# A change to a kernel

A Trainium2 kernel in raw Bass. Each change is traced through the code before it is run; then its result is given, and at the end why.

## The inputs

From the reference program:

~~~python
kernel_name = 'mk_adj_resnorm_d1_adj_r2_a086b0'
_drawn_inputs = setup_inputs
def setup_inputs(seed: int=0):
    np.random.seed(seed)
    _w = jnp.asarray
    def _rec_inputs():
        import jax
        import jax.numpy as jnp
        _gk = jax.random.key(seed)
        x = -0.0005963 + 1.001 * jax.random.normal(jax.random.fold_in(_gk, 1), (2048, 256), jnp.float32)
        _a = jax.random.bernoulli(jax.random.fold_in(_gk, 2), 0.00195312, (2048, 2048))
        _a = jnp.logical_or(_a, jnp.swapaxes(_a, -1, -2))
        _a = jnp.logical_or(_a, jnp.eye(2048, dtype=bool))
        _af = _a.astype(jnp.float32)
        adj = _af
        return (x, adj)
    x, adj = _rec_inputs()
    def _L0_gnn_setup():
        import jax, jax.numpy as jnp
        import numpy as np
        N = 3072
        D_IN = 256
        D_OUT = 256
        DENSITY = 0.005
        key = jax.random.key(seed)
        ks = jax.random.split(key, 12)
        x = jax.random.normal(ks[0], (N, D_IN), dtype=jnp.float32)
        adj_a = (jax.random.uniform(ks[1], (N, N)) < DENSITY).astype(jnp.float32)
        adj_b = (jax.random.uniform(ks[2], (N, N)) < DENSITY).astype(jnp.float32)
        W_sa = jax.random.normal(ks[3], (D_IN, D_OUT), dtype=jnp.float32) * (1.414 / np.sqrt(D_IN + D_OUT))
        a_sa = jax.random.normal(ks[4], (1, 2 * D_OUT), dtype=jnp.float32) * (1.414 / np.sqrt(1 + 2 * D_OUT))
        stdv = 1.0 / np.sqrt(D_OUT)
        W_gcnb = jax.random.uniform(ks[5], (D_IN, D_OUT), minval=-stdv, maxval=stdv, dtype=jnp.float32)
        b_gcnb = jax.random.uniform(ks[6], (D_OUT,), minval=-stdv, maxval=stdv, dtype=jnp.float32)
        s = 1.0 / np.sqrt(2 * D_IN)
        Wa = jax.random.uniform(ks[7], (1, 2 * D_IN), minval=-s, maxval=s, dtype=jnp.float32)
        ba = jax.random.uniform(ks[8], (1,), minval=-s, maxval=s, dtype=jnp.float32)
        Wb = jax.random.uniform(ks[9], (1, 2 * D_IN), minval=-s, maxval=s, dtype=jnp.float32)
        bb = jax.random.uniform(ks[10], (1,), minval=-s, maxval=s, dtype=jnp.float32)
        return {'x': x, 'adj_a': adj_a, 'adj_b': adj_b, 'W_sa': W_sa, 'a_sa': a_sa, 'W_gcnb': W_gcnb, 'b_gcnb': b_gcnb, 'Wa': Wa, 'ba': ba, 'Wb': Wb, 'bb': bb}
    _L0_gnn_all = _L0_gnn_setup()
    _L0_gnn_in = {k: v for k, v in _L0_gnn_all.items() if k in ('W_sa', 'a_sa', 'W_gcnb', 'b_gcnb', 'Wa', 'ba', 'Wb', 'bb')}
    del _L0_gnn_all
    return {'x': x, 'adj': adj, 'L0_gnn_W_sa': _L0_gnn_in['W_sa'], 'L0_gnn_a_sa': _L0_gnn_in['a_sa'], 'L0_gnn_W_gcnb': _L0_gnn_in['W_gcnb'], 'L0_gnn_b_gcnb': _L0_gnn_in['b_gcnb'], 'L0_gnn_Wa': _L0_gnn_in['Wa'], 'L0_gnn_ba': _L0_gnn_in['ba'], 'L0_gnn_Wb': _L0_gnn_in['Wb'], 'L0_gnn_bb': _L0_gnn_in['bb']}
def setup_inputs(seed=0):
    import zlib
    import numpy as np
    out = dict(_drawn_inputs(seed))
    spreads = {}
    factors = {'L0_gnn_a_sa': 2.97, 'L0_gnn_b_gcnb': 8.0, 'L0_gnn_Wa': 2.918}
    for name, (base, spread) in spreads.items():
        noise = np.random.default_rng([zlib.crc32(name.encode()), seed]).standard_normal(out[name].shape)
        drawn = base * np.exp(spread * noise) if base else spread * noise
        out[name] = jnp.asarray(drawn.astype(out[name].dtype))
    for name, factor in factors.items():
        out[name] = (out[name] * factor).astype(out[name].dtype)
    return out
~~~

## The kernel

This version passes the check below.

~~~python
from contextlib import ExitStack
import concourse.bass as bass
from concourse import mybir
P = 128
ALU = mybir.AluOpType
ACT = mybir.ActivationFunctionType
F32 = mybir.dt.float32
F32R = mybir.dt.float32r
BF16 = mybir.dt.bfloat16
SLOPE = 0.01
EPS_ATTN = 1e-5
EPS_NORM = 1e-5
def gnn_layer(nc, x, adj, W_sa, a_sa, W_gcnb, b_gcnb, Wa, ba, Wb, bb, out):
    N, D = x.shape
    TILES = N // P
    KC = D // P
    QB = 4
    QPT = TILES // QB
    QUADS = TILES * QPT
    GT = 2
    QPG = GT * QPT
    GROUPS = TILES // GT
    ROWS = 4
    ADJ_IN, ADJ_TURNED, ADJ_T = 3, 3, 6
    FULL, E = 2, 4
    PRO = 4
    FIRST = PRO
    HEAD = 4
    LAST = TILES - 1
    WARM = (7, 1, 1)
    PAIRS = TILES // 2
    LINE = 16
    C_LR = D
    C_G = D + LINE
    C_NBR = C_G + D
    C_OWN = C_NBR + 2
    WC = 2 * (D + LINE)
    G_COLS, E_COLS = D + 4, D + 2
    FW = 2 * D + LINE
    LO_PASS = slice(0, D)
    HI_PASS_G = slice(D, 2 * D + 4)
    HI_PASS_E = slice(D, 2 * D + 2)
    FEAT = slice(0, D)
    SMALL_HI = slice(D, D + 2)
    SMALL_LO = slice(D + 2, D + 4)
    SCALE_HI, SCALE_LO = 2 * D, 2 * D + 1
    with ExitStack() as ctx:
        def sb(name, shape, dt=F32):
            return ctx.enter_context(nc.sbuf_tensor(name, shape, dt))
        def psum(name):
            return ctx.enter_context(nc.psum_tensor(name, [P, 512], F32))
        def sem(name):
            return ctx.enter_context(nc.semaphore(name))
        ident = sb("ident", [P, P])
        w_raw = sb("w_raw", [P, KC, WC])
        w_hi = sb("w_hi", [P, KC, WC], F32R)
        w_lo = sb("w_lo", [P, KC, WC], F32R)
        gate_rows = sb("gate_rows", [4 * KC, P])
        bias_row = sb("bias_row", [P, D])
        x_in = sb("x_in", [P, PAIRS, 2, D])
        score_n99 = sb("score_n99", [P, TILES, 2])
        small_g = sb("small_g", [P, TILES, 4])
        node_scale = sb("node_scale", [P, TILES, 1])
        row_eps = sb("row_eps", [P, TILES])
        sl_row = sb("sl_row", [P, N])
        sl_tiles = sb("sl_tiles", [TILES, P])
        sl_dram = nc.dram_tensor("sl_dram", [TILES, P], F32, kind="Internal").ap()
        h = sb("h", [P, TILES, FW], F32R)
        y = sb("y", [P, TILES, FW], F32R)
        adj_in = sb("adj_in", [P, ADJ_IN, N], BF16)
        adj_turned = sb("adj_turned", [P, ADJ_TURNED, TILES, P], BF16)
        expo = sb("expo", [P, 2, TILES, GT * P])
        adjT = sb("adjT", [P, ADJ_T, QB * P], F32R)
        e_full = sb("e_full", [P, FULL, QB * P])
        e_hi = sb("e_hi", [P, E, QB * P], F32R)
        e_lo = sb("e_lo", [P, E, QB * P], F32R)
        a_spread = expo[:, 1, 0:2].rearrange("p k i -> p (k i)")
        xT_hi = e_hi[:, 2:4].rearrange("p e (t d) -> p (e t) d", d=D)
        xT_lo = e_lo[:, 2:4].rearrange("p e (t d) -> p (e t) d", d=D)
        row = sb("row", [P, ROWS, D])
        gates = sb("gates", [P, 2, 4])
        stats = sb("stats", [P, 2, 6])
        moments = sb("moments", [P, ROWS, 2])
        rstd = sb("rstd", [P, 2, 1])
        norm_consts = sb("norm_consts", [P, 2])
        gate_bias = sb("gate_bias", [P, 2])
        tr = [psum(f"tr{i}") for i in range(4)]
        acc_e = [psum(f"acc_e{i}") for i in range(2)]
        acc_g = [psum(f"acc_g{i}") for i in range(2)]
        def bank_g(t):
            return acc_e[t % 2] if 2 <= t < HEAD else acc_g[t % 2]
        def bank_e(t):
            return acc_g[t % 2] if t < 2 else acc_e[t % 2]
        w_sa_in = sem("w_sa_in")
        w_gcnb_in = sem("w_gcnb_in")
        gate_rows_in = sem("gate_rows_in")
        a_in = sem("a_in")
        biases_in = sem("biases_in")
        x_loaded = [sem(f"x_loaded{i}") for i in range(PAIRS)]
        adj_loaded = [sem(f"adj_loaded{i}") for i in range(ADJ_IN)]
        turned = [sem(f"turned{i}") for i in range(ADJ_TURNED)]
        stored = [sem(f"stored{i}") for i in range(ROWS)]
        ident_zero = sem("ident_zero")
        ident_ready = sem("ident_ready")
        nbr_lo_ready = sem("nbr_lo_ready")
        small_g_ready = sem("small_g_ready")
        gate_cols_tr = sem("gate_cols_tr")
        warm_ready = sem("warm_ready")
        score_w = sem("score_w")
        w_sa_hi = sem("w_sa_hi")
        w_sa_lo = sem("w_sa_lo")
        w_gcnb_hi = sem("w_gcnb_hi")
        w_gcnb_lo = sem("w_gcnb_lo")
        small_hi = sem("small_hi")
        score_w_lo = sem("score_w_lo")
        gate_w_lo = sem("gate_w_lo")
        xT_tr = sem("xT_tr")
        xT_hi_ready = sem("xT_hi_ready")
        xT_lo_ready = sem("xT_lo_ready")
        proj_e_done = sem("proj_e_done")
        proj_g_done = sem("proj_g_done")
        node_scale_ready = sem("node_scale_ready")
        h_hi_ready = sem("h_hi_ready")
        h_lo_ready = sem("h_lo_ready")
        scale_col_hi = sem("scale_col_hi")
        scale_col_lo = sem("scale_col_lo")
        y_hi_ready = sem("y_hi_ready")
        y_lo_ready = sem("y_lo_ready")
        sl_tr = sem("sl_tr")
        sl_spread = sem("sl_spread")
        sl_tiles_tr = sem("sl_tiles_tr")
        sl_tiles_ready = sem("sl_tiles_ready")
        sl_in_dram = sem("sl_in_dram")
        sl_loaded = sem("sl_loaded")
        cols_ready = sem("cols_ready")
        row_scale_exp = sem("row_scale_exp")
        expo_ready = sem("expo_ready")
        adjT_ready = [sem(f"adjT_ready{i}") for i in range(2)]
        e_ready = sem("e_ready")
        e_hi_ready = sem("e_hi_ready")
        e_lo_ready = sem("e_lo_ready")
        adj_mm_done = sem("adj_mm_done")
        mm_done = sem("mm_done")
        last_mm_done = sem("last_mm_done")
        logit_part = sem("logit_part")
        logit_ready = sem("logit_ready")
        den_part = sem("den_part")
        den_ready = sem("den_ready")
        gate_tanh = sem("gate_tanh")
        den_inv_ready = sem("den_inv_ready")
        gate_ready = sem("gate_ready")
        coef_ready = sem("coef_ready")
        g_scaled = sem("g_scaled")
        bias_added = sem("bias_added")
        z_part = sem("z_part")
        z_ready = sem("z_ready")
        z_tanh = sem("z_tanh")
        y_ready = sem("y_ready")
        stats_ready = sem("stats_ready")
        mom_ready = sem("mom_ready")
        norm_consts_ready = sem("norm_consts_ready")
        var_ready = sem("var_ready")
        rstd_ready = sem("rstd_ready")
        out_ready = sem("out_ready")
        x_pairs = x.rearrange("(n s p) d -> n p s d", s=2, p=P)
        adj_rows = adj.rearrange("(t p) j -> t p j", p=P)
        out_rows = out.rearrange("(t p) d -> t p d", p=P)
        LOADED = 16
        BIASES = 3 * LOADED
        SPREAD, SPREAD_AT = 2, HEAD
        sl_banks = [tr[1], tr[2]]
        block = ctx.enter_context(nc.Block())
        def node_tiles():
            return range(HEAD, TILES - 2)
        @block.sync
        def _(sp):
            nc.sync.dma_start(x_in[:, 0], x_pairs[0]).then_inc(x_loaded[0], 16)
            nc.sync.dma_start(gate_rows[0:2 * KC, :],
                              Wa.rearrange("o (c p) -> (o c) p", p=P)).then_inc(gate_rows_in, 16)
            nc.sync.dma_start(gate_rows[2 * KC:4 * KC, :],
                              Wb.rearrange("o (c p) -> (o c) p", p=P)).then_inc(gate_rows_in, 16)
            nc.sync.dma_start(a_spread, a_sa.partition_broadcast(P)).then_inc(a_in, 16)
            for n in range(1, PAIRS):
                if n >= 2:
                    sp.wait_ge(x_loaded[n - 2], LOADED)
                nc.sync.dma_start(x_in[:, n], x_pairs[n]).then_inc(x_loaded[n], 16)
            nc.sync.dma_start(bias_row[:], b_gcnb.partition_broadcast(P)).then_inc(biases_in, 16)
            nc.sync.dma_start(gate_bias[:, 0:1], ba.partition_broadcast(P)).then_inc(biases_in, 16)
            nc.sync.dma_start(gate_bias[:, 1:2], bb.partition_broadcast(P)).then_inc(biases_in, 16)
            def turn_adj(t):
                sp.wait_ge(adj_loaded[t % ADJ_IN], LOADED * (t // ADJ_IN + 1))
                if t >= ADJ_TURNED:
                    for parity in range(2):
                        sp.wait_ge(adjT_ready[parity], QPT // 2 * (t - ADJ_TURNED + 1))
                nc.sync.dma_start_transpose(adj_turned[:, t % ADJ_TURNED],
                                            adj_in[:, t % ADJ_IN]).then_inc(turned[t % ADJ_TURNED], 16)
            def store_row(t):
                sp.wait_ge(out_ready, t + 1)
                nc.sync.dma_start(out_rows[t], row[:, t % ROWS]).then_inc(stored[t % ROWS], 16)
            for t in range(2 * ADJ_TURNED):
                turn_adj(t)
            for t in range(TILES):
                store_row(t)
                if t + 2 * ADJ_TURNED < TILES:
                    turn_adj(t + 2 * ADJ_TURNED)
            for s in range(ROWS):
                sp.wait_ge(stored[s], LOADED * (TILES // ROWS))
        @block.gpsimd
        def _(pool):
            nc.gpsimd.memset(ident[:], 0.0).then_inc(ident_zero, 1)
            pool.wait_ge(ident_zero, 1)
            nc.gpsimd.affine_select(out=ident[:], in_=ident[:], compare_op=ALU.not_equal, fill=1.0, base=0,
                                    pattern=[[-1, P]], channel_multiplier=1).then_inc(ident_ready, 1)
            nc.gpsimd.memset(norm_consts[:, 0:1], EPS_NORM).then_inc(norm_consts_ready, 1)
            nc.gpsimd.memset(norm_consts[:, 1:2], -0.5).then_inc(norm_consts_ready, 1)
            pool.wait_ge(norm_consts_ready, 2)
            def load_adj(t):
                if t >= ADJ_IN:
                    pool.wait_ge(turned[t % ADJ_TURNED], LOADED * (t // ADJ_TURNED))
                nc.gpsimd.dma_start(adj_in[:, t % ADJ_IN], adj_rows[t]).then_inc(adj_loaded[t % ADJ_IN], 16)
            def deviation(t):
                pool.wait_ge(mom_ready, t + 1)
                nc.gpsimd.tensor_tensor(rstd[:, t % 2], moments[:, t % ROWS, 1:2], norm_consts[:, 0:1],
                                        ALU.add).then_inc(var_ready, 1)
                pool.wait_ge(var_ready, t + 1)
                nc.gpsimd.tensor_tensor(rstd[:, t % 2], rstd[:, t % 2], norm_consts[:, 1:2],
                                        ALU.pow).then_inc(rstd_ready, 1)
            def normalise(t):
                deviation(t)
                pool.wait_ge(rstd_ready, t + 1)
                nc.gpsimd.tensor_scalar(row[:, t % ROWS], row[:, t % ROWS], moments[:, t % ROWS, 0:1], rstd[:, t % 2],
                                        ALU.subtract, ALU.mult).then_inc(out_ready, 1)
            pool.wait_ge(w_gcnb_hi, 1)
            nc.gpsimd.tensor_tensor(w_lo[:, :, C_G:C_G + D], w_raw[:, :, C_G:C_G + D],
                                    w_hi[:, :, C_G:C_G + D].bitcast(F32), ALU.subtract).then_inc(w_gcnb_lo, 1)
            pool.wait_ge(w_sa_hi, 1)
            nc.gpsimd.tensor_tensor(w_lo[:, :, 0:D], w_raw[:, :, 0:D], w_hi[:, :, 0:D].bitcast(F32),
                                    ALU.subtract).then_inc(w_sa_lo, 1)
            for t, pair in ((0, 2), (1, 4)):
                pool.wait_ge(x_loaded[pair], LOADED)
                load_adj(t)
            for t in range(2, 2 * ADJ_IN):
                load_adj(t)
            pool.wait_ge(sl_tiles_ready, 1)
            nc.gpsimd.dma_start(sl_dram, sl_tiles[:]).then_inc(sl_in_dram, 16)
            pool.wait_ge(sl_in_dram, LOADED)
            rest = slice(SPREAD * GT * P, N)
            nc.gpsimd.dma_start(sl_row[:, rest],
                                sl_dram.rearrange("t p -> (t p)")[rest].partition_broadcast(P)).then_inc(sl_loaded, 16)
            for t in range(LAST):
                if t + 2 * ADJ_IN < TILES:
                    load_adj(t + 2 * ADJ_IN)
                normalise(t)
            deviation(LAST)
        @block.tensor
        def _(pe):
            def transpose_x(t):
                if t % 2 == 0:
                    pe.wait_ge(x_loaded[t // 2], LOADED)
                if t >= PRO:
                    pe.wait_ge(xT_lo_ready, t - PRO + 1)
                if t == SPREAD_AT + 5:
                    pe.wait_ge(sl_spread, 1)
                for k in range(KC):
                    last = nc.tensor.transpose(tr[t % PRO][:, k * P:(k + 1) * P],
                                               x_in[:, t // 2, t % 2, k * P:(k + 1) * P], ident[:])
                last.then_inc(xT_tr, 1)
            def project_g(t):
                begin_g(t)
                end_g(t)
            def begin_g(t):
                pe.wait_ge(xT_hi_ready, t + 1)
                if HEAD <= t < HEAD + 2:
                    pe.wait_ge(h_lo_ready, t - HEAD + 1)
                if t >= HEAD:
                    pe.wait_ge(y_lo_ready, t - 1)
                if t == 0:
                    pe.wait_ge(w_gcnb_hi, 1)
                    pe.wait_ge(small_hi, 1)
                multiply_hi(bank_g(t), xT_hi, t, C_G, G_COLS, True)
                pe.wait_ge(xT_lo_ready, t + 1)
                multiply_hi(bank_g(t), xT_lo, t, C_G, G_COLS, False)
            def end_g(t):
                if t == 0:
                    pe.wait_ge(w_gcnb_lo, 1)
                    pe.wait_ge(gate_w_lo, 1)
                multiply_lo(bank_g(t), t, C_G, G_COLS).then_inc(proj_g_done, 1)
            def project_e(t):
                if t < HEAD:
                    pe.wait_ge(y_lo_ready, t + 1)
                else:
                    pe.wait_ge(h_lo_ready, t - 1)
                if t == 0:
                    pe.wait_ge(w_sa_hi, 1)
                    pe.wait_ge(small_hi, 2)
                multiply_hi(bank_e(t), xT_hi, t, 0, E_COLS, True)
                multiply_hi(bank_e(t), xT_lo, t, 0, E_COLS, False)
                if t == 0:
                    pe.wait_ge(w_sa_lo, 1)
                    pe.wait_ge(score_w_lo, 1)
                multiply_lo(bank_e(t), t, 0, E_COLS).then_inc(proj_e_done, 1)
            def multiply_hi(ps, xt, t, col, cols, first):
                for k in range(KC):
                    nc.tensor.matmul(ps[:, 0:cols], xt[:, t % PRO, k * P:(k + 1) * P], w_hi[:, k, col:col + cols],
                                     start=(first and k == 0), stop=False)
            def multiply_lo(ps, t, col, cols):
                for k in range(KC):
                    last = nc.tensor.matmul(ps[:, 0:cols], xT_hi[:, t % PRO, k * P:(k + 1) * P],
                                            w_lo[:, k, col:col + cols], start=False, stop=(k == KC - 1))
                return last
            def keep_busy(count):
                for _ in range(count):
                    nc.tensor.matmul(acc_g[1][:], e_hi[:, 0, 0:P], e_hi[:, 0, 0:4 * P], start=True, stop=True)
            pe.wait_ge(warm_ready, 1)
            keep_busy(WARM[0])
            pe.wait_ge(ident_ready, 1)
            transpose_x(0)
            keep_busy(WARM[1])
            transpose_x(1)
            pe.wait_ge(gate_rows_in, 2 * LOADED)
            nc.tensor.transpose(tr[3][:, 0:4 * KC], gate_rows[:], ident[0:4 * KC, 0:4 * KC]).then_inc(gate_cols_tr, 1)
            keep_busy(WARM[2])
            begin_g(0)
            begin_g(1)
            transpose_x(2)
            end_g(0)
            pe.wait_ge(gate_w_lo, 1)
            transpose_x(3)
            end_g(1)
            project_g(2)
            project_g(3)
            project_e(0)
            transpose_x(4)
            project_e(1)
            transpose_x(5)
            project_e(2)
            project_e(3)
            def spread_sl(grp):
                for k in range(GT):
                    last = nc.tensor.transpose(sl_banks[grp][:, k * P:(k + 1) * P],
                                               score_n99[:, GT * grp + k, 0:1].broadcast_to([P, P]), ident[:])
                last.then_inc(sl_tr, 1)
            def node_tile(t):
                transpose_x(t + 2)
                project_g(t)
                if t == SPREAD_AT:
                    pe.wait_ge(h_lo_ready, GT)
                    pe.wait_ge(xT_lo_ready, t + 2)
                    spread_sl(0)
                project_e(t)
            for t in node_tiles():
                node_tile(t)
            def multiply_adj(n):
                tile, q = n // QPT, n % QPT
                ps_g = acc_g[tile % 2]
                if q == 0 and tile >= 2:
                    pe.wait_ge(g_scaled, tile - 1)
                pe.wait_ge(adjT_ready[n % 2], n // 2 + 1)
                for b in range(QB):
                    j = q * QB + b
                    blk = adjT[:, n % ADJ_T, b * P:(b + 1) * P]
                    if j == TILES - 1:
                        nc.tensor.matmul(ps_g[:, FEAT], blk, y[:, j, LO_PASS], start=False, stop=False,
                                         skip_group_check=True)
                    last = nc.tensor.matmul(ps_g[:, 0:D + 4], blk, y[:, j, HI_PASS_G], start=(j == 0),
                                            stop=(j == TILES - 1))
                    if j < TILES - 1:
                        last = nc.tensor.matmul(ps_g[:, FEAT], blk, y[:, j, LO_PASS], start=False, stop=False,
                                                skip_group_check=True)
                last.then_inc(adj_mm_done, 1)
            def multiply_e(n):
                tile, q = n // QPT, n % QPT
                ps_e = acc_e[tile % 2]
                if q == 0 and tile >= 2:
                    pe.wait_ge(z_ready, tile - 1)
                pe.wait_ge(e_hi_ready, n + 1)
                for b in range(QB):
                    j = q * QB + b
                    blk = e_hi[:, n % E, b * P:(b + 1) * P]
                    nc.tensor.matmul(ps_e[:, 0:D + 2], blk, h[:, j, HI_PASS_E], start=(j == 0), stop=False)
                    if tile < LAST:
                        nc.tensor.matmul(ps_e[:, FEAT], blk, h[:, j, LO_PASS], start=False, stop=False,
                                         skip_group_check=True)
                pe.wait_ge(e_lo_ready, n + 1)
                for b in range(QB):
                    j = q * QB + b
                    last = nc.tensor.matmul(ps_e[:, 0:D + 2], e_lo[:, n % E, b * P:(b + 1) * P], h[:, j, HI_PASS_E],
                                            start=False, stop=(j == TILES - 1))
                last.then_inc(mm_done, 1)
            def multiply_e_rest(n):
                q = n % QPT
                for b in range(QB):
                    j = q * QB + b
                    last = nc.tensor.matmul(tr[3][:, 0:D], e_hi[:, n % E, b * P:(b + 1) * P], h[:, j, LO_PASS],
                                            start=(j == 0), stop=(j == TILES - 1))
                return last
            for t in (TILES - 2, LAST):
                project_g(t)
                project_e(t)
            pe.wait_ge(y_lo_ready, LAST)
            pe.wait_ge(nbr_lo_ready, 1)
            for n in range(QPT - 1):
                multiply_adj(n)
            pe.wait_ge(h_lo_ready, TILES)
            nc.tensor.transpose(tr[0][0:TILES, 0:P], score_n99[:, :, 0], ident[:]).then_inc(sl_tiles_tr, 1)
            spread_sl(1)
            pe.wait_ge(y_lo_ready, TILES)
            pe.wait_ge(nbr_lo_ready, 2)
            multiply_adj(QPT - 1)
            pe.wait_ge(scale_col_lo, 1)
            for n in range(QUADS):
                if QPT <= n + 1 < QUADS:
                    multiply_adj(n + 1)
                multiply_e(n)
            for n in range(QUADS - QPT, QUADS):
                last = multiply_e_rest(n)
            last.then_inc(last_mm_done, 1)
        @block.scalar
        def _(act):
            def split_x(t):
                act.wait_ge(xT_tr, t + 1)
                if t >= PRO:
                    act.wait_ge(proj_e_done, t - PRO + 1)
                nc.scalar.copy(xT_hi[:, t % PRO], tr[t % PRO][:, 0:D]).then_inc(xT_hi_ready, 1)
            def scale_node(t):
                act.wait_ge(proj_e_done, t + 1)
                nc.scalar.activation(node_scale[:, t], bank_e(t)[:, C_LR + 1:C_LR + 2], ACT.Exp,
                                     scale=-SLOPE).then_inc(node_scale_ready, 1)
            def take_h(t):
                act.wait_ge(node_scale_ready, t + 1)
                nc.scalar.mul(h[:, t, D:2 * D], bank_e(t)[:, 0:D], node_scale[:, t, 0:1]).then_inc(h_hi_ready, 1)
            def take_y(t):
                act.wait_ge(proj_g_done, t + 1)
                nc.scalar.copy(y[:, t, D:2 * D + 2], bank_g(t)[:, 0:D + 2]).then_inc(y_hi_ready, 1)
            def first_exponential(j):
                act.wait_ge(h_lo_ready, j + 1)
                nc.scalar.activation(expo[:, 0, j], sl_row[:, 0:GT * P], ACT.Exp,
                                     bias=score_n99[:, j, 1:2]).then_inc(expo_ready, 1)
            def node_tile(t):
                if t == SPREAD_AT + 1:
                    act.wait_ge(sl_spread, 1)
                take_y(t)
                split_x(t + 2)
                if t == SPREAD_AT:
                    act.wait_ge(sl_tr, 1)
                    nc.scalar.copy(sl_row[:, 0:GT * P], sl_banks[0][:, 0:GT * P]).then_inc(sl_spread, 1)
                scale_node(t)
                take_h(t)
                if t > SPREAD_AT:
                    first_exponential(t - SPREAD_AT - 1)
            nc.scalar.dma_start(w_raw[:, :, C_G:C_G + D],
                                W_gcnb.rearrange("(k p) d -> p k d", p=P)).then_inc(w_gcnb_in, 16)
            nc.scalar.dma_start(w_raw[:, :, 0:D], W_sa.rearrange("(k p) d -> p k d", p=P)).then_inc(w_sa_in, 16)
            split_x(0)
            act.wait_ge(w_gcnb_in, LOADED)
            nc.scalar.copy(w_hi[:, :, C_G:C_G + D], w_raw[:, :, C_G:C_G + D]).then_inc(w_gcnb_hi, 1)
            split_x(1)
            act.wait_ge(w_sa_in, LOADED)
            nc.scalar.copy(w_hi[:, :, 0:D], w_raw[:, :, 0:D]).then_inc(w_sa_hi, 1)
            split_x(2)
            take_y(0)
            split_x(3)
            take_y(1)
            take_y(2)
            take_y(3)
            scale_node(0)
            take_h(0)
            split_x(4)
            scale_node(1)
            take_h(1)
            split_x(5)
            for t in range(2, HEAD):
                scale_node(t)
                take_h(t)
            for t in node_tiles():
                node_tile(t)
            def exponentiate(grp, part):
                each = TILES // QPG
                for j in range(each * part, each * part + each):
                    last = nc.scalar.activation(expo[:, grp % 2, j], sl_row[:, GT * P * grp:GT * P * (grp + 1)],
                                                ACT.Exp, bias=score_n99[:, j, 1:2])
                last.then_inc(expo_ready, each)
            def copy_adjT(n):
                tile, q = n // QPT, n % QPT
                if q == 0:
                    act.wait_ge(turned[tile % ADJ_TURNED], LOADED * (tile // ADJ_TURNED + 1))
                if n >= ADJ_T:
                    act.wait_ge(adj_mm_done, n - ADJ_T + 1)
                    act.wait_ge(e_ready, n - ADJ_T + 1)
                nc.scalar.copy(adjT[:, n % ADJ_T].rearrange("p (b i) -> p b i", b=QB),
                               adj_turned[:, tile % ADJ_TURNED, q * QB:(q + 1) * QB]).then_inc(adjT_ready[0], 1)
            def round_e(n):
                act.wait_ge(e_ready, n + 1)
                if n >= E:
                    act.wait_ge(mm_done, n - E + 1)
                nc.scalar.copy(e_hi[:, n % E], e_full[:, n % FULL]).then_inc(e_hi_ready, 1)
            def tanh_gates(tile):
                slot = tile % 2
                act.wait_ge(logit_ready, tile + 1)
                nc.scalar.activation(gates[:, slot, 0:2], gates[:, slot, 0:2], ACT.Tanh,
                                     scale=0.5).then_inc(gate_tanh, 1)
            def scale_g(tile):
                slot = tile % 2
                act.wait_ge(gate_ready, tile + 1)
                if tile >= ROWS:
                    act.wait_ge(stored[tile % ROWS], LOADED * (tile // ROWS))
                nc.scalar.mul(row[:, tile % ROWS], acc_g[slot][:, FEAT], gates[:, slot, 1:2]).then_inc(g_scaled, 1)
            def tanh_z(tile):
                act.wait_ge(z_ready, tile + 1)
                r = row[:, tile % ROWS]
                nc.scalar.activation(r, r, ACT.Tanh, scale=0.5).then_inc(z_tanh, 1)
            copy_adjT(0)
            take_y(TILES - 2)
            scale_node(TILES - 2)
            take_h(TILES - 2)
            take_y(LAST)
            copy_adjT(2)
            scale_node(LAST)
            take_h(LAST)
            nc.scalar.copy(h[:, :, SCALE_HI], node_scale[:, :, 0]).then_inc(scale_col_hi, 1)
            round_e(0)
            for j in range(TILES - 3 - SPREAD_AT, TILES - 2):
                first_exponential(j)
            round_e(1)
            for j in range(TILES - 2, TILES):
                first_exponential(j)
            act.wait_ge(sl_tr, 2)
            nc.scalar.copy(sl_row[:, GT * P:2 * GT * P], sl_banks[1][:, 0:GT * P]).then_inc(sl_spread, 1)
            nc.scalar.activation(row_eps[:], score_n99[:, :, 0], ACT.Exp,
                                 scale=-SLOPE / (1.0 - SLOPE)).then_inc(row_scale_exp, 1)
            copy_adjT(4)
            act.wait_ge(sl_spread, 2)
            for n in range(QUADS):
                tile, k = n // QPT, n % QPT
                if n + 5 < QUADS and n % 2 == 1:
                    copy_adjT(n + 5)
                if n + 2 < QUADS:
                    round_e(n + 2)
                if k == 0 and tile > 0:
                    tanh_gates(tile - 1)
                if k == 1 and tile > 0:
                    scale_g(tile - 1)
                if n == QPG:
                    act.wait_ge(sl_loaded, LOADED)
                if n + QPG < QUADS:
                    exponentiate(n // QPG + 1, n % QPG)
                if k == 2 and tile > 0:
                    tanh_z(tile - 1)
            tanh_gates(LAST)
            scale_g(LAST)
            tanh_z(LAST)
        @block.vector
        def _(dve):
            def split_x(t):
                dve.wait_ge(xT_hi_ready, t + 1)
                nc.vector.tensor_tensor(xT_lo[:, t % PRO], tr[t % PRO][:, 0:D], xT_hi[:, t % PRO].bitcast(F32),
                                        ALU.subtract).then_inc(xT_lo_ready, 1)
            def take_h(t):
                dve.wait_ge(h_hi_ready, t + 1)
                nc.vector.tensor_scalar(score_n99[:, t], bank_e(t)[:, C_LR:C_LR + 2], SLOPE - 1.0, None, ALU.mult)
                nc.vector.scalar_tensor_tensor(out=h[:, t, 0:D], in0=bank_e(t)[:, 0:D], scalar=node_scale[:, t, 0:1],
                                               in1=h[:, t, D:2 * D].bitcast(F32),
                                               op0=ALU.mult, op1=ALU.subtract).then_inc(h_lo_ready, 1)
            def take_y(t):
                dve.wait_ge(y_hi_ready, t + 1)
                nc.vector.tensor_copy(small_g[:, t], bank_g(t)[:, D:D + 4]).then_inc(small_g_ready, 1)
                nc.vector.tensor_tensor(y[:, t, LO_PASS], bank_g(t)[:, FEAT], y[:, t, D:2 * D].bitcast(F32),
                                        ALU.subtract).then_inc(y_lo_ready, 1)
            def rest_nbr(first, end):
                dve.wait_ge(small_g_ready, end)
                nc.vector.tensor_tensor(y[:, first:end, 2 * D + 2:2 * D + 4], small_g[:, first:end, 0:2],
                                        y[:, first:end, 2 * D:2 * D + 2].bitcast(F32),
                                        ALU.subtract).then_inc(nbr_lo_ready, 1)
            def node_tile(t):
                take_y(t)
                split_x(t + 2)
                take_h(t)
            nc.vector.memset(e_hi[:, 0].bitcast(F32), 0.0).then_inc(warm_ready, 1)
            split_x(0)
            gate_cols = tr[3][:, 0:4 * KC].rearrange("p (b o k) -> p k o b", b=2, o=2)
            gate_w_hi = w_hi[:, :, C_NBR:C_NBR + 4].rearrange("p k (o b) -> p k o b", o=2)
            dve.wait_ge(gate_cols_tr, 1)
            nc.vector.tensor_copy(gate_w_hi, gate_cols).then_inc(small_hi, 1)
            dve.wait_ge(small_hi, 1)
            nc.vector.tensor_tensor(w_lo[:, :, C_NBR:C_NBR + 4].rearrange("p k (o b) -> p k o b", o=2),
                                    gate_cols, gate_w_hi.bitcast(F32), ALU.subtract).then_inc(gate_w_lo, 1)
            split_x(1)
            def multiply_a(k, side):
                nc.vector.tensor_tensor_reduce(
                    out=e_full[:, k, side * D:(side + 1) * D], in0=w_raw[:, k, 0:D],
                    in1=a_spread[:, side * D:(side + 1) * D], scale=1.0, scalar=0.0, op0=ALU.mult, op1=ALU.add,
                    accum_out=w_raw[:, k, C_LR + side:C_LR + side + 1]).then_inc(score_w, 1)
            dve.wait_ge(w_sa_in, LOADED)
            dve.wait_ge(a_in, LOADED)
            multiply_a(0, 0)
            multiply_a(0, 1)
            split_x(2)
            multiply_a(1, 0)
            multiply_a(1, 1)
            split_x(3)
            dve.wait_ge(score_w, 2 * KC)
            nc.vector.tensor_copy(w_hi[:, :, C_LR:C_LR + 2], w_raw[:, :, C_LR:C_LR + 2]).then_inc(small_hi, 1)
            dve.wait_ge(small_hi, 2)
            nc.vector.tensor_tensor(w_lo[:, :, C_LR:C_LR + 2], w_raw[:, :, C_LR:C_LR + 2],
                                    w_hi[:, :, C_LR:C_LR + 2].bitcast(F32), ALU.subtract).then_inc(score_w_lo, 1)
            for t in range(HEAD):
                take_y(t)
            take_h(0)
            split_x(4)
            take_h(1)
            split_x(5)
            for t in range(2, HEAD):
                take_h(t)
            for t in node_tiles():
                node_tile(t)
            def mask_e(n):
                tile, q, grp = n // QPT, n % QPT, n // QPG
                dve.wait_ge(adjT_ready[n % 2], n // 2 + 1)
                dve.wait_ge(expo_ready, TILES * grp + QB * (q + 1))
                if n >= FULL:
                    dve.wait_ge(e_lo_ready, n - FULL + 1)
                nc.vector.scalar_tensor_tensor(
                    out=e_full[:, n % FULL].rearrange("p (b i) -> p b i", b=QB),
                    in0=adjT[:, n % ADJ_T].bitcast(F32).rearrange("p (b i) -> p b i", b=QB), scalar=0.0,
                    in1=expo[:, grp % 2, q * QB:(q + 1) * QB, (tile % GT) * P:(tile % GT + 1) * P],
                    op0=ALU.not_equal, op1=ALU.min).then_inc(e_ready, 1)
            def copy_adjT(n):
                tile, q = n // QPT, n % QPT
                if q == 1:
                    dve.wait_ge(turned[tile % ADJ_TURNED], LOADED * (tile // ADJ_TURNED + 1))
                if n >= ADJ_T:
                    dve.wait_ge(adj_mm_done, n - ADJ_T + 1)
                nc.vector.tensor_copy(adjT[:, n % ADJ_T].rearrange("p (b i) -> p b i", b=QB),
                                      adj_turned[:, tile % ADJ_TURNED, q * QB:(q + 1) * QB]).then_inc(adjT_ready[1], 1)
            def rest_e(n):
                if n >= E:
                    dve.wait_ge(mm_done, n - E + 1)
                dve.wait_ge(e_hi_ready, n + 1)
                nc.vector.tensor_tensor(e_lo[:, n % E], e_full[:, n % FULL], e_hi[:, n % E].bitcast(F32),
                                        ALU.subtract).then_inc(e_lo_ready, 1)
            def add_logits(tile):
                slot = tile % 2
                dve.wait_ge(adj_mm_done, QPT * (tile + 1))
                nc.vector.tensor_tensor(gates[:, slot, 0:2], acc_g[slot][:, SMALL_LO],
                                        small_g[:, tile, 2:4],
                                        ALU.add).then_inc(logit_part, 1)
                dve.wait_ge(logit_part, tile + 1)
                nc.vector.tensor_tensor(gates[:, slot, 0:2], acc_g[slot][:, SMALL_HI], gates[:, slot, 0:2],
                                        ALU.add).then_inc(logit_ready, 1)
            def make_gates(tile):
                gate = gates[:, tile % 2]
                dve.wait_ge(gate_tanh, tile + 1)
                nc.vector.tensor_scalar(gate[:, 0:2], gate[:, 0:2], 0.5, 0.5, ALU.mult, ALU.add).then_inc(gate_ready, 1)
            def invert_den(tile):
                slot, done = tile % 2, tile + 1
                gate = gates[:, slot]
                dve.wait_ge(mm_done, QPT * (tile + 1))
                nc.vector.tensor_tensor(gate[:, 2:3], acc_e[slot][:, D:D + 1],
                                        row_eps[:, tile:tile + 1], ALU.add).then_inc(den_part, 1)
                dve.wait_ge(den_part, done)
                nc.vector.tensor_tensor(gate[:, 2:3], acc_e[slot][:, D + 1:D + 2], gate[:, 2:3],
                                        ALU.add).then_inc(den_ready, 1)
                dve.wait_ge(den_ready, done)
                nc.vector.reciprocal(gate[:, 2:3], gate[:, 2:3]).then_inc(den_inv_ready, 1)
            def make_attention_coef(tile):
                done, gate = tile + 1, gates[:, tile % 2]
                dve.wait_ge(den_inv_ready, done)
                dve.wait_ge(gate_ready, done)
                nc.vector.tensor_tensor(gate[:, 3:4], gate[:, 2:3], gate[:, 0:1], ALU.mult).then_inc(coef_ready, 1)
            def add_bias(tile):
                slot, done = tile % 2, tile + 1
                dve.wait_ge(g_scaled, done)
                r = row[:, tile % ROWS]
                nc.vector.scalar_tensor_tensor(out=r, in0=bias_row[:], scalar=gates[:, slot, 1:2], in1=r,
                                               op0=ALU.mult, op1=ALU.add).then_inc(bias_added, 1)
            def add_attention(tile, ready):
                slot, done = tile % 2, tile + 1
                dve.wait_ge(coef_ready, done)
                dve.wait_ge(bias_added, done)
                r = row[:, tile % ROWS]
                nc.vector.scalar_tensor_tensor(out=r, in0=acc_e[slot][:, FEAT], scalar=gates[:, slot, 3:4], in1=r,
                                               op0=ALU.mult, op1=ALU.add).then_inc(ready, 1)
            def add_residual(tile):
                slot, done = tile % 2, tile + 1
                r = row[:, tile % ROWS]
                dve.wait_ge(z_tanh, done)
                nc.vector.scalar_tensor_tensor(out=r, in0=r, scalar=0.5, in1=x_in[:, tile // 2, tile % 2],
                                               op0=ALU.mult, op1=ALU.add).then_inc(y_ready, 1)
                dve.wait_ge(y_ready, done)
                nc.vector.bn_stats(stats[:, slot], r).then_inc(stats_ready, 1)
                dve.wait_ge(stats_ready, done)
                nc.vector.bn_aggr(moments[:, tile % ROWS], stats[:, slot]).then_inc(mom_ready, 1)
            copy_adjT(1)
            take_y(TILES - 2)
            rest_nbr(0, LAST)
            take_h(TILES - 2)
            take_y(LAST)
            rest_nbr(LAST, TILES)
            mask_e(0)
            take_h(LAST)
            dve.wait_ge(scale_col_hi, 1)
            nc.vector.tensor_tensor(h[:, :, SCALE_LO], node_scale[:, :, 0], h[:, :, SCALE_HI].bitcast(F32),
                                    ALU.subtract).then_inc(scale_col_lo, 1)
            copy_adjT(3)
            mask_e(1)
            rest_e(0)
            rest_e(1)
            mask_e(2)
            dve.wait_ge(sl_tiles_tr, 1)
            nc.vector.tensor_copy(sl_tiles[:], tr[0][0:TILES, 0:P]).then_inc(sl_tiles_ready, 1)
            for n in range(QUADS):
                tile, k = n // QPT, n % QPT
                if n + 3 < QUADS:
                    mask_e(n + 3)
                if n + 2 < QUADS:
                    rest_e(n + 2)
                if n % 2 == 0 and n + 5 < QUADS:
                    copy_adjT(n + 5)
                if n == 2:
                    dve.wait_ge(biases_in, BIASES)
                    for b in range(2):
                        nc.vector.tensor_scalar(small_g[:, :, 2 + b], small_g[:, :, 2 + b], gate_bias[:, b:b + 1], None,
                                                ALU.add).then_inc(cols_ready, 1)
                    dve.wait_ge(row_scale_exp, 1)
                    nc.vector.tensor_scalar(row_eps[:], row_eps[:], EPS_ATTN, None, ALU.mult).then_inc(cols_ready, 1)
                    dve.wait_ge(cols_ready, 3)
                if k == 0 and tile > 0:
                    invert_den(tile - 1)
                    make_gates(tile - 1)
                if k == 1 and tile > 0:
                    make_attention_coef(tile - 1)
                    add_bias(tile - 1)
                    add_attention(tile - 1, z_ready)
                if k == 3 and tile > 0:
                    add_residual(tile - 1)
                if k == 3:
                    add_logits(tile)
            make_gates(LAST)
            add_bias(LAST)
            invert_den(LAST)
            make_attention_coef(LAST)
            add_attention(LAST, z_part)
            dve.wait_ge(last_mm_done, 1)
            dve.wait_ge(z_part, 1)
            nc.vector.scalar_tensor_tensor(out=row[:, LAST % ROWS], in0=tr[3][:, 0:D], scalar=gates[:, LAST % 2, 3:4],
                                           in1=row[:, LAST % ROWS], op0=ALU.mult, op1=ALU.add).then_inc(z_ready, 1)
            add_residual(LAST)
            r = row[:, LAST % ROWS]
            dve.wait_ge(rstd_ready, TILES)
            nc.vector.tensor_scalar(r, r, moments[:, LAST % ROWS, 0:1], rstd[:, LAST % 2],
                                    ALU.subtract, ALU.mult).then_inc(out_ready, 1)
_INS = ['x', 'adj', 'L0_gnn_W_sa', 'L0_gnn_a_sa', 'L0_gnn_W_gcnb', 'L0_gnn_b_gcnb',
        'L0_gnn_Wa', 'L0_gnn_ba', 'L0_gnn_Wb', 'L0_gnn_bb']
_OUTS = [((2048, 256), 'float32')]
def kernel(**inputs):
    import numpy as _np
    import concourse.bacc as _bacc
    from concourse import mybir as _mybir
    from concourse.bass_utils import run_bass_kernel_spmd as _run
    nc = _bacc.Bacc("TRN2", target_bir_lowering=False, num_devices=1)
    arrays, args = {}, []
    for name in _INS:
        a = _np.ascontiguousarray(inputs[name])
        arrays[f"in_{name}_dram"] = a
        args.append(nc.dram_tensor(f"in_{name}_dram", a.shape, _mybir.dt.from_np(a.dtype), kind="ExternalInput").ap())
    for i, (shape, dtype) in enumerate(_OUTS):
        dt = _mybir.dt.from_np(_np.dtype(dtype))
        args.append(nc.dram_tensor(f"out_{i}_dram", shape, dt, kind="ExternalOutput").ap())
    gnn_layer(nc, *args)
    r = _run(nc, [arrays], core_ids=[0])
    return r.results[0]["out_0_dram"]
~~~

## The check

Each version is built for the chip and then run in the instruction-level simulator with its race detector on. The run must end, and the outputs must be finite and agree with the reference within bounds. A version can fail by a data race, a semaphore race, a deadlock, NaN or inf, wrong values, a read of memory that it has not written, or a refusal by the build. The simulator fills memory that was never written with NaN and refuses most reads of bytes that still belong to an earlier tile.

## Change 1, to the kernel above

~~~diff
--- before.py
+++ after.py
@@ -340,16 +340,17 @@
                     last = nc.tensor.transpose(sl_banks[grp][:, k * P:(k + 1) * P],
                                                score_n99[:, GT * grp + k, 0:1].broadcast_to([P, P]), ident[:])
                 last.then_inc(sl_tr, 1)
-            def node_tile(t):
+            def node_pair(t):
                 transpose_x(t + 2)
-                project_g(t)
-                if t == SPREAD_AT:
-                    pe.wait_ge(h_lo_ready, GT)
-                    pe.wait_ge(xT_lo_ready, t + 2)
-                    spread_sl(0)
-                project_e(t)
-            for t in node_tiles():
-                node_tile(t)
+                transpose_x(t + 3)
+                for u in (t, t + 1):
+                    project_g(u)
+                    if u == SPREAD_AT:
+                        pe.wait_ge(h_lo_ready, GT)
+                        spread_sl(0)
+                    project_e(u)
+            for t in range(HEAD, TILES - 2, 2):
+                node_pair(t)
             def multiply_adj(n):
                 tile, q = n // QPT, n % QPT
                 ps_g = acc_g[tile % 2]
~~~

### Trace

1. The diff is one hunk in the tensor-engine block.
 - `node_tile(t)` becomes `node_pair(t)`, looped over `range(HEAD, TILES - 2, 2)`, which is 4, 6, 8, 10, 12.
 - `transpose_x(t + 3)` is issued right after `transpose_x(t + 2)`, so it moves ahead of `project_g(t)` and `project_e(t)`. It touches `tr[(t+3) % 4]`, `xT_tr` and `xT_lo_ready`.
 - `project_g(u)` and `project_e(u)` keep their relative order. They touch `acc_g`, `acc_e`, `proj_g_done` and `proj_e_done`.
 - At `u == SPREAD_AT` (4) the wait on `h_lo_ready` stays, while `pe.wait_ge(xT_lo_ready, t + 2)` is gone. `spread_sl(0)` writes `tr[1]` and increments `sl_tr`.

2. Loop coverage. The old range 4..13 transposed tiles 6..15 and projected 4..13. The pairs transpose (6,7), (8,9), (10,11), (12,13), (14,15) and project (4,5) through (12,13). `xT_tr` still rises in tile order, so `act.wait_ge(xT_tr, t + 1)` keeps its meaning. `x_loaded` is waited only for even tiles. Tile t+2 is even and covers t+3, which lies in the same `x_in` pair. Coverage closes.

3. Is the early `transpose_x(t + 3)` safe on its PSUM bank? It carries `pe.wait_ge(xT_lo_ready, t - PRO + 1)`.
 - Tile 7 waits for 4, so `split_x(3)` on the vector engine has finished with `tr[3]`. That subtract itself waited on `xT_hi_ready` 4, so the scalar copy is finished too.
 - Tile 11 (pair 8) waits for 8, meaning `split_x(7)`, the last use of `tr[3]`.
 - Tile 15 (pair 12) waits for 12, meaning `split_x(11)`.
 - The transposes write only `tr`. The `xT_hi` slots are rewritten by ACT behind `act.wait_ge(proj_e_done, t - PRO + 1)`. The early transpose is protected by its own wait.

4. Can the new order deadlock? For pair 4, tile 7 needs `xT_lo_ready` 4, which comes from the prologue.
 - For pair 6, tile 8 needs 5 and tile 9 needs 6. `split_x(5)` comes from DVE before its node loop, and needs `xT_tr` 6 and `proj_e_done` 2, both issued earlier on PE.
 - Tile 9 also needs `sl_spread` 1. ACT gives that in `node_tile(4)` after `take_y(4)` (`proj_g_done` 5), `split_x(6)` (`xT_tr` 7, `proj_e_done` 3) and `sl_tr` 1. All of these come from pair 4 or earlier.
 - For pair 12, tile 15 needs `xT_lo_ready` 12. That is `split_x(11)`, run in DVE's `node_tile(9)` after `take_y(9)`, whose projection belongs to pair 8.
 - No wait asks for something issued later on PE. There is no cycle.

5. Accumulator banks. `begin_g(5)` still waits `h_lo_ready` 2 and `y_lo_ready` 4 before writing `acc_g[1]`. `project_e(5)` waits `h_lo_ready` 4 before `acc_e[1]`. In the middle, `begin_g(8)` waits `y_lo_ready` 7, so tile 6's reader has left `acc_g[0]`, and `project_e(8)` waits `h_lo_ready` 7 for `acc_e[0]`. These waits live inside the functions and are not moved. They close.

6. The removed wait. `sl_banks = [tr[1], tr[2]]`, so `spread_sl(0)` writes columns 0 to 255 of `tr[1]`. The preceding tenant is x tile 5, since 5 % 4 = 1. `transpose_x(5)` wrote it in the prologue, and two engines read it:
 - ACT: `nc.scalar.copy(xT_hi[:, t % PRO], tr[t % PRO][:, 0:D])`.
 - DVE: `nc.vector.tensor_tensor(xT_lo[:, t % PRO], tr[t % PRO][:, 0:D], ...)`, which brings `xT_lo_ready` to 6.
 In the original, t + 2 was 6, exactly the end of that subtract. Question: does another wait reach the same point?

7. PE waits between `transpose_x(5)` and `spread_sl(0)`, with values:
 - `project_e(2)` and `project_e(3)`: `y_lo_ready` 3 and 4.
 - `transpose_x(6)` and `transpose_x(7)`: `xT_lo_ready` 3 and 4, plus `x_loaded[3]`.
 - `begin_g(4)`: `xT_hi_ready` 5, `h_lo_ready` 1, `y_lo_ready` 3, `xT_lo_ready` 5.
 - The spread itself: `h_lo_ready` 2.
 The `xT_lo_ready` maximum is 5, which is `split_x(4)`. The `xT_hi_ready` maximum is 5, which is ACT's `split_x(4)` also.

8. Could `h_lo_ready` 2 imply the read through program order? DVE runs `take_h(0)`, `split_x(4)`, `take_h(1)`, `split_x(5)`. The second `h_lo_ready` increment is on `take_h(1)`, directly before `split_x(5)`. So the wait clears before the subtract out of `tr[1]` has to start. ACT runs `take_h(1)` and then `split_x(5)`, and DVE's `take_h(1)` depends only on ACT's `take_h(1)`, so the ACT copy is likewise not covered. `y_lo_ready` 4 lies earlier still on DVE.

9. Consequence. After `h_lo_ready` 2, PE may write `tr[1]` while DVE (and possibly ACT) still reads tile 5 from the same bank and all four quadrants. The Trainium skill's PSUM page says two different engines on one bank and quadrant at once raise a collision error, and that PSUM must be semaphore-guarded by bank. If the write won, `xT_lo` for tile 5 would be formed from scores instead of x. Engines are independent, and only semaphores order them, so the pair is unordered whatever the timing.

10. Remaining spot: tile 9 into `tr[1]` still waits `sl_spread` 1, and the ACT copy of the spread still waits `sl_tr` 1. `spread_sl(1)` into `tr[2]` comes after `h_lo_ready` 16, past `split_x(14)`. Both close.

11. Weighing. The loop regrouping, the bank reuse by early transposes and the semaphore progress all hold. The one fault is the dropped `xT_lo_ready` 6: `spread_sl(0)` on PE against `split_x(5)` on DVE and ACT over `tr[1]`. No semaphore path orders them, so an ordering-based detector should flag it on any schedule. Wrong values would only follow on some timings. The forecast is a data race on the PSUM bank `tr[1]`.

Verdict before the run: it fails with a data race (chance of passing: 4 in 100).

### Result

The version failed with a data race.

~~~text
PsumBankConflict: PSUM bank conflict (core 0): PE WRITE(tr1) and the earlier Activation READ(tr1) both use PSUM bank 1, partitions 0-31, and nothing orders them: the earlier instruction is Activation instruction #18 and engine PE is only synchronized with Activation instructions through #17.
Prior Instruction I-2189 : ACT TensorCopy wait:S[proj_e_done]>=2 out=[dt.float32r@e_hi_set+1280:[[2048, 128], [1, 256]]] in=[dt.float32@tr1_set:[[512, 128], [1, 256]]]  update:S[xT_hi_ready]++1
Current Instruction I-428 :  PE Matmult wait:S[h_lo_ready]>=2 out=[dt.float32@tr1_set:[[512, 128], [1, 128]]] in=[dt.float32@ident_set:[[128, 128], [1, 128]], dt.float32@score_n99_set:[[32, 128], [0, 128]]] start_tensor_calc=True stop_tensor_calc=True is_transpose=True tile_size=(128, 128) tile_position=(0, 0) 
~~~

## Trying a fix

Step 6 found it. The PE write to `tr1` after `h_lo_ready` >= 2 is `spread_sl(0)`; Activation #18, with `proj_e_done` >= 2, is ACT's `split_x(5)` copy. PE knows Activation only through #17, so the spread needs `xT_lo_ready` 6 again, written `u + 2`.

~~~diff
--- before.py
+++ after.py
@@ -348,4 +348,5 @@
                     if u == SPREAD_AT:
                         pe.wait_ge(h_lo_ready, GT)
+                        pe.wait_ge(xT_lo_ready, u + 2)
                         spread_sl(0)
                     project_e(u)
~~~

`xT_lo_ready` 6 comes from `split_x(5)` on DVE, which had waited for ACT's copy, so both readers of `tr[1]` finish before the spread. Its needs, `xT_tr` 6 and `proj_e_done` 2, are issued earlier on PE, so no deadlock arises. The paired transposes keep their own bank waits. The remaining risk is a second fault in the regrouping that the first one hid, which looks small. Chance of passing: 95 in 100.

The patched version passed the check.

The pass confirms that a wait for `xT_lo_ready` 6 before `spread_sl(0)` orders both readers of `tr[1]`, and that the paired loop hides no second fault from this check; the patched version was not run on a chip. The patch cures the fault. It restores the order that the kernel had at this place and gives up no part of the change: `transpose_x(t + 3)` stays early and the pairs stay.

## Why change 1 failed

A quadrant of a PSUM bank may be rewritten only after every engine that reads its last tenant there has finished, and here, between these engines, only a semaphore gives that order. Before the change, `pe.wait_ge(xT_lo_ready, t + 2)` covered both readers of tile 5 with one wait: DVE's `split_x(5)` raises the count, and it had itself waited for ACT's copy through `xT_hi_ready`.

A chip is exposed too: the Trainium skill's PSUM page says that a TensorE write and another engine's access to one bank and quadrant at once raise `PSUM_COLLISION`, with wrong reads.

The trace in hindsight. The forecast was right. Steps 6 to 8 decided it: the lost value 6 was set against a remaining maximum of 5 for both split semaphores, and `h_lo_ready` 2 was shown to come before `split_x(5)` on both engines.

The message names the ACT copy, which step 8 had found uncovered. The unordered DVE read is supported by the code but not named by the message.

The patched version keeps the early `transpose_x(t + 3)` and the paired loop, which bears out steps 3 to 5 for the simulator's check. No step rested on left-out lines.

To carry over. When a wait before a write to a PSUM bank disappears, find the bank's last tenant and every engine that reads it, and check that the remaining waits reach past each of those reads rather than to the instruction before.
